# A change to a kernel

A Trainium2 kernel in raw Bass. Each change is traced through the code before it is run; then its result is given, and at the end why.

## The inputs

From the reference program:

~~~python
kernel_name = 'mk_gnn_preln_d1_gnn_r8_f757e2'
_drawn_inputs = setup_inputs
def setup_inputs(seed: int=0):
    np.random.seed(seed)
    _w = jnp.asarray
    def _rec_inputs():
        import jax
        import jax.numpy as jnp
        _gk = jax.random.key(seed)
        x = -0.0005121 + 1.001 * jax.random.normal(jax.random.fold_in(_gk, 1), (6250, 64), jnp.float32)
        src = jax.random.randint(jax.random.fold_in(_gk, 2), (200000,), 0, 6250, jnp.int32)
        dst = jax.random.randint(jax.random.fold_in(_gk, 3), (200000,), 0, 6250, jnp.int32)
        _o = jnp.argsort(dst, stable=True)
        src = src[_o]
        dst = dst[_o]
        node_vec = jax.random.uniform(jax.random.fold_in(_gk, 12), (6250,), jnp.float32, 0.0, 0.999957)
        return (x, src, dst, node_vec)
    x, src, dst, node_vec = _rec_inputs()
    def _L0_gnn_setup():
        import jax, jax.numpy as jnp
        import numpy as np
        N_NODES = 6250
        N_EDGES = 50000
        D_IN = 64
        D_OUT = 64
        G_HID = 128
        F_HID = 64
        HEADS = 4
        NEG_SLOPE = 0.2
        def _lrelu(v):
            return jnp.where(v >= 0, v, NEG_SLOPE * v)
        key = jax.random.key(seed)
        ks = jax.random.split(key, 8)
        x = jax.random.normal(ks[0], (N_NODES, D_IN), dtype=jnp.float32)
        edge_index = jax.random.randint(ks[1], (2, N_EDGES), 0, N_NODES, dtype=jnp.int64)
        pos = jax.random.uniform(ks[2], (N_NODES,), dtype=jnp.float32)
        s = 0.05
        gate_w1 = jax.random.normal(ks[3], (HEADS, F_HID, 2 * D_IN), dtype=jnp.float32) * s
        gate_w2 = jax.random.normal(ks[4], (HEADS, 1, F_HID), dtype=jnp.float32) * s
        msg_w1 = jax.random.normal(ks[5], (HEADS, G_HID, 2 * D_IN), dtype=jnp.float32) * s
        msg_w2 = jax.random.normal(ks[6], (HEADS, D_OUT, G_HID), dtype=jnp.float32) * s
        return {'x': x, 'edge_index': edge_index, 'pos': pos, 'gate_w1': gate_w1, 'gate_w2': gate_w2, 'msg_w1': msg_w1, 'msg_w2': msg_w2}
    _L0_gnn_all = _L0_gnn_setup()
    _L0_gnn_in = {k: v for k, v in _L0_gnn_all.items() if k in ('gate_w1', 'gate_w2', 'msg_w1', 'msg_w2')}
    del _L0_gnn_all
    return {'x': x, 'src': src, 'dst': dst, 'node_vec': node_vec, 'L0_gnn_gate_w1': _L0_gnn_in['gate_w1'], 'L0_gnn_gate_w2': _L0_gnn_in['gate_w2'], 'L0_gnn_msg_w1': _L0_gnn_in['msg_w1'], 'L0_gnn_msg_w2': _L0_gnn_in['msg_w2']}
def setup_inputs(seed=0):
    import zlib
    import numpy as np
    out = dict(_drawn_inputs(seed))
    spreads = {}
    factors = {}
    for name, (base, spread) in spreads.items():
        noise = np.random.default_rng([zlib.crc32(name.encode()), seed]).standard_normal(out[name].shape)
        drawn = base * np.exp(spread * noise) if base else spread * noise
        out[name] = jnp.asarray(drawn.astype(out[name].dtype))
    for name, factor in factors.items():
        out[name] = (out[name] * factor).astype(out[name].dtype)
    return out
~~~

## The kernel

This version passes the check below. Parts that the changes do not touch are left out, as marked.

~~~python
from contextlib import ExitStack
import concourse.bass as bass
from concourse import mybir
F32 = mybir.dt.float32
F16 = mybir.dt.float16
BF16 = mybir.dt.bfloat16
I32 = mybir.dt.int32
ALU = mybir.AluOpType
ACT = mybir.ActivationFunctionType
AX = mybir.AxisListType
RMAX = bass.bass_isa.ReduceOp.max
P = 128
NEG_SLOPE = 0.2
EPS = 1e-5
GROUP = 256
TILES = GROUP // P
SLOTS = 6
BATCH = 8
H_SCALE = 256.0
PAD_KEY = 255
def gnn_preln_kernel(nc, x, src, dst, node_vec, gate_w1, gate_w2, msg_w1, msg_w2, out):
    N, D = x.shape
    E = src.shape[0]
    HEADS, G_HID, _ = msg_w1.shape
    F_HID = gate_w1.shape[1]
    assert D == 64 and G_HID == P and F_HID == 64 and HEADS == 4
    BLOCKS = -(-N // P)
    LAST = N - (BLOCKS - 1) * P
    BUCKETS = BLOCKS + 1
    NJ = -(-E // P)
    NJ += -NJ % (2 * BATCH)
    FULL = E // NJ
    REST = E - FULL * NJ
    GROUPS = (P * NJ + BUCKETS * (GROUP - 1)) // GROUP
    GROUPS += -GROUPS % SLOTS
    BODIES = GROUPS // SLOTS
    T = GROUPS * TILES
    TC = -(-T // P)
    HID_CHUNKS = (HEADS * F_HID + HEADS * G_HID) // P
    PAIRS = HID_CHUNKS // 2
    VALS = HEADS * D
    VROW = VALS + HEADS + 1
    HROW = D + 1
    assert FULL == P - 1 and BUCKETS <= F_HID and D * 2 == P
    key_d = nc.dram_tensor("key_d", [P, T], I32).ap()
    key_flat = key_d.rearrange("p (t o) -> (p t) o", o=1)
    place_d = nc.dram_tensor("place_d", [TC * P, P], BF16).ap()
    place_flat = place_d.rearrange("t p -> (t p)")
    node_d = nc.dram_tensor("node_d", [BUCKETS * P, HROW], F32).ap()
    with ExitStack() as ctx:
        def sb(name, shape, dt):
            return ctx.enter_context(nc.sbuf_tensor(name, shape, dt))
        def ps(name, shape, dt=F32):
            return ctx.enter_context(nc.psum_tensor(name, shape, dt))
        def sem(name):
            return ctx.enter_context(nc.semaphore(name))
# ... lines 57 to 59 left out
        before = sb("before", [P, P], F32)
# ... lines 61 to 65 left out
        xs = sb("xs", [P, BLOCKS, D], F32)
# ... lines 67 to 69 left out
        stat = sb("stat", [P, 6, BLOCKS], F32)
        pos_rows = sb("pos_rows", [64, P], F32)
        w1 = sb("w1", [P, HID_CHUNKS, P], F32)
        w1_hi = sb("w1_hi", [P, HID_CHUNKS, P], F16)
        w1_lo = sb("w1_lo", [P, HID_CHUNKS, P], F16)
        w2 = sb("w2", [P, 2, P], F32)
        w2t = sb("w2t", [P, HEADS, D], F32)
        gw2 = sb("gw2", [P, 2, HEADS], F32)
        gw2s = sb("gw2s", [P, 2, HEADS], F32)
        wmax = sb("wmax", [P, 6], F32)
        wexp = sb("wexp", [P, 3], I32)
        acc = sb("acc", [P, BUCKETS, VROW], F32)
        work = acc[:, :, :].rearrange("p b r -> p (b r)")[:, 0:8 * NJ].rearrange("p (k j) -> p k j", j=NJ)
        h32 = work[:, 6:8, :].rearrange("p k j -> p (k j)")[:, 0:BLOCKS * D].rearrange("p (b d) -> p b d", d=D)
# ... lines 84 to 113 left out
        place_bc = sb("place_bc", [P, SLOTS, GROUP], BF16)
        hblk = sb("hblk", [P, SLOTS, D], F32)
        pick = sb("pick", [P, 2, GROUP], F16)
        feat = sb("feat", [P, 2, 2, GROUP], F16)
        hidden = sb("hidden", [P, 2, PAIRS, 2, GROUP], F32)
        alpha = sb("alpha", [P, 2, TILES, HEADS], F32)
        expa = sb("expa", [P, 2, TILES, HEADS], F32)
        hid_s = sb("hid_s", [P, PAIRS, 2, GROUP], F32)
        alpha_s = sb("alpha_s", [P, TILES, HEADS], F32)
        beta_s = sb("beta_s", [P, TILES, VALS], F32)
        beta = sb("beta", [P, 2, TILES, VALS], F32)
        vals = sb("vals", [P, 2, TILES, VROW], F32)
        leave = sb("leave", [P, 2, TILES, P], F32)
        inv = sb("inv", [P, 3, BLOCKS, HEADS], F32)
        empty = sb("empty", [P, BLOCKS], F32)
        ps_a = [ps(f"ps_a{c}", [P, 2, GROUP]) for c in range(PAIRS)]
        ps_x = ps("ps_x", [P, 2, GROUP])
        ps_b = ps("ps_b", [P, TILES, VALS])
        ps_g = ps("ps_g", [P, 512])[:, 0:TILES * HEADS].rearrange("p (t h) -> p t h", h=HEADS)
        ps_s = ps("ps_s", [P, 512])[:, 0:VROW]
        ps_t = ps("ps_t", [P, 8, P], BF16)
        ps_pos = ps_b[:, :, :].rearrange("p t v -> p (t v)")[:, 0:64]
        ps_a_flat = [ps_a[c][:, :, :].rearrange("p a g -> p (a g)") for c in range(PAIRS)]
        ps_w = [ps_a[c][:, 0, :].rearrange("p (a e) -> p a e", a=2) for c in range(PAIRS)]
        s_const = sem("s_const")
# ... lines 139 to 146 left out
        s_wt = sem("s_wt")
        s_wmax = sem("s_wmax")
        s_wmaxa = sem("s_wmaxa")
        s_wcopy = sem("s_wcopy")
        s_node = sem("s_node")
        s_nout = sem("s_nout")
        s_blk = sem("s_blk")
        s_bias = sem("s_bias")
# ... lines 155 to 179 left out
        s_feat = sem("s_feat")
        s_l1 = sem("s_l1")
        s_hid = sem("s_hid")
        s_gate = sem("s_gate")
        s_hids = sem("s_hids")
        s_alphas = sem("s_alphas")
        s_betas = sem("s_betas")
        s_alpha = sem("s_alpha")
        s_expa = sem("s_expa")
        s_l2 = sem("s_l2")
        s_beta = sem("s_beta")
        s_wgt = sem("s_wgt")
        s_vals = sem("s_vals")
# ... lines 193 to 199 left out
        N_CONST = 11
        N_XIN = 4
        N_WIN = 6
        @block.sync
        def _(sp):
            sp.wait_ge(s_pre, 5)
            sp.dma_start(src_i[0:FULL, :], src[0:FULL * NJ].rearrange("(p j) -> p j", j=NJ)).then_inc(s_ein, 16)
            sp.dma_start(src_i[FULL:FULL + 1, 0:REST], src[FULL * NJ:E].rearrange("(p j) -> p j", p=1)).then_inc(s_ein, 16)
            sp.dma_start(dst_i[0:FULL, :], dst[0:FULL * NJ].rearrange("(p j) -> p j", j=NJ)).then_inc(s_ein, 16)
            sp.dma_start(dst_i[FULL:FULL + 1, 0:REST], dst[FULL * NJ:E].rearrange("(p j) -> p j", p=1)).then_inc(s_ein, 16)
            sp.dma_start(xs[:, 0:BLOCKS - 1, :],
                         x[0:(BLOCKS - 1) * P, :].rearrange("(b p) d -> p b d", p=P)).then_inc(s_xin, 16)
            sp.dma_start(xs[0:LAST, BLOCKS - 1, :], x[(BLOCKS - 1) * P:N, :]).then_inc(s_xin, 16)
            sp.dma_start(pos_rows[0:BLOCKS - 1, :],
                         node_vec[0:(BLOCKS - 1) * P].rearrange("(b p) -> b p", p=P)).then_inc(s_xin, 16)
            sp.dma_start(pos_rows[BLOCKS - 1:BLOCKS, 0:LAST],
                         node_vec[(BLOCKS - 1) * P:N].rearrange("(b p) -> b p", b=1)).then_inc(s_xin, 16)
            sp.dma_start(w1[:, 0:2, :], gate_w1.rearrange("(c a) f e -> (a f) c e", a=2)).then_inc(s_win, 16)
            sp.dma_start(w1[:, 2:2 + HEADS, :], msg_w1.rearrange("h f e -> f h e")).then_inc(s_win, 16)
            for h in range(HEADS):
                sp.dma_start(w2[(h % 2) * D:(h % 2 + 1) * D, h // 2, :], msg_w2[h, :, :]).then_inc(s_win, 16)
            sp.dma_start(key_d, skey[:, :]).then_inc(s_pad, 16)
            sp.wait_ge(s_node, 1)
            sp.dma_start(node_d.rearrange("(b p) r -> p b r", p=P), node[:, :, :]).then_inc(s_nout, 16)
            for u in range(2):
                sp.wait_ge(s_scat[u], 16 * NJ // 2)
            sp.dma_start(skey[:, :], key_d).then_inc(s_skey, 16)
            sp.wait_ge(s_ptc, 2)
            sp.dma_start(place_d.rearrange("(a t) p -> t a p", t=P), place_t[:, :, :]).then_inc(s_pout, 16)
            sp.wait_ge(s_pout, 16)
            sp.wait_ge(s_nout, 16)
            sp.wait_ge(s_blkrow, 1)
            def load(g, i, u):
                blk = sp.value_load(blk_row[0:1, bass.ds(g, 1)], min_val=0, max_val=BLOCKS)
                if i is not None:
                    sp.wait_ge(s_x, SLOTS * i + u - SLOTS + 1)
                    sp.wait_ge(s_pick, SLOTS * i + u - SLOTS + 1)
                sp.dma_start(hblk[:, u, :], node_d[bass.ds(blk * P, P), 0:D]).then_inc(s_in[u], 16)
                sp.dma_start(place_bc[:, u, :],
                             place_flat[bass.ds(g * GROUP, GROUP)].rearrange("(o n) -> o n", o=1)
                             .to_broadcast([P, GROUP])).then_inc(s_in[u], 16)
            for u in range(SLOTS):
                load(u, None, u)
            with sp.Fori(1, BODIES) as i:
                for u in range(SLOTS):
                    load(i * SLOTS + u, i, u)
            sp.wait_ge(s_final, 1)
            sp.dma_start(out[0:(BLOCKS - 1) * P, :].rearrange("(b p) d -> p b d", p=P),
                         xc[:, 0:BLOCKS - 1, :]).then_inc(s_out, 16)
            sp.dma_start(out[(BLOCKS - 1) * P:N, :], xc[0:LAST, BLOCKS - 1, :]).then_inc(s_out, 16)
            sp.wait_ge(s_out, 32)
        @block.gpsimd
        def _(pool):
# ... lines 253 to 269 left out
            pool.tensor_copy(ident_b[:, :], ident[:, :]).then_inc(s_const, 1)
            pool.memset(rank[:, :], 0.0).then_inc(s_const, 1)
            pool.wait_ge(s_wmax, 1)
            pool.partition_all_reduce(wmax[:, 1:2], wmax[:, 0:1], P, RMAX).then_inc(s_wmaxa, 1)
            pool.wait_ge(s_const, N_CONST)
            pool.wait_ge(s_picked, 1)
            pool.tensor_tensor(rank[:, :], rank[:, :], picked[:, 0, :], ALU.add).then_inc(s_rank, 1)
# ... lines 277 to 310 left out
            def weigh(g, s):
                pool.wait_ge(s_wgt, g + 1)
                pool.wait_ge(s_beta, g + 1)
                pool.tensor_tensor(vals[:, s, :, 0:VALS].rearrange("p t (h d) -> p t h d", d=D),
                                   beta[:, s, :, :].rearrange("p t (h d) -> p t h d", d=D),
                                   vals[:, s, :, VALS:VALS + HEADS].unsqueeze(3).to_broadcast([P, TILES, HEADS, D]),
                                   ALU.mult).then_inc(s_vals, 1)
            def step(i, u, last=False):
                g = i * SLOTS + u
                if u == 0:
                    if not (isinstance(i, int) and i == 0):
                        gather(g + SLOTS - 1, i, SLOTS - 1)
                elif not last:
                    gather(g + SLOTS - 1, i + 1, u - 1)
                weigh(g, u % 2)
# ... lines 326 to 335 left out
        def _(act):
            act.wait_ge(s_pre, 5)
            for h in range(HEADS):
                act.dma_start(gw2[(h % 2) * F_HID:(h % 2 + 1) * F_HID, h // 2, h:h + 1],
                              gate_w2[h, :, :].rearrange("o f -> f o")).then_inc(s_win, 16)
            act.wait_ge(s_var, 1)
            act.activation(stat[:, 3, :], stat[:, 2, :], ACT.Sqrt).then_inc(s_std, 1)
# ... lines 343 to 348 left out
                act.wait_ge(s_bias, b)
                act.activation(sign_out[:, :], blk_b[:, :], ACT.Sign, bias=bias[:, 0:1],
                               accum_out=sign_sum[:, bass.ds(b, 1)]).then_inc(s_sign, 1)
            def scaled(g, c):
                act.wait_ge(s_l1, g * PAIRS + c + 1)
                if not (isinstance(g, int) and g < 1):
                    act.wait_ge(s_hid, g * PAIRS + (c - PAIRS + 1))
                act.activation(hid_s[:, c, :, :], ps_a[c][:, :, :], ACT.Copy, scale=NEG_SLOPE).then_inc(s_hids, 1)
            def copy_feat(g, s):
                act.wait_ge(s_x, g + 1)
                act.activation(feat[:, s, :, :], ps_x[:, :, :], ACT.Copy).then_inc(s_feat, 1)
            def step(g, s, left=3):
                early = isinstance(g, int) and g < 2
                if left > 2:
                    copy_feat(g + 2, s)
                if left > 1:
                    for c in range(PAIRS):
                        scaled(g + 1, c)
                act.wait_ge(s_gate, g + 1)
                if not (isinstance(g, int) and g < 1):
                    act.wait_ge(s_alpha, g)
                act.activation(alpha_s[:, :, :], ps_g[:, :, :], ACT.Copy, scale=NEG_SLOPE).then_inc(s_alphas, 1)
                act.wait_ge(s_alpha, g + 1)
                if not early:
                    act.wait_ge(s_wgt, g - 1)
                act.activation(expa[:, s, :, :], alpha[:, s, :, :], ACT.Exp).then_inc(s_expa, 1)
                act.wait_ge(s_l2, g + 1)
                if not (isinstance(g, int) and g < 1):
                    act.wait_ge(s_beta, g)
                act.activation(beta_s[:, :, :], ps_b[:, :, :], ACT.Copy, scale=NEG_SLOPE).then_inc(s_betas, 1)
            copy_feat(0, 0)
            copy_feat(1, 1)
            for c in range(PAIRS):
                scaled(0, c)
            for u in range(SLOTS):
                step(u, u % 2)
            with act.Fori(1, BODIES - 1) as i:
                for u in range(SLOTS):
                    step(i * SLOTS + u, u % 2)
            for u in range(SLOTS):
                step((BODIES - 1) * SLOTS + u, u % 2, left=SLOTS - u)
        @block.vector
        def _(dve):
            chain = [0]
            def link(ins):
                chain[0] += 1
                ins.then_inc(s_v, 1)
                dve.wait_ge(s_v, chain[0])
            dve.memset(src_i[96:P, :], BLOCKS * P).then_inc(s_pre, 1)
            dve.memset(dst_i[96:P, :], 0).then_inc(s_pre, 1)
            dve.memset(xs[:, BLOCKS - 1, :], 0.0).then_inc(s_pre, 1)
            dve.memset(gw2[:, :, :], 0.0)
            dve.memset(pos_rows[:, :], 0.0).then_inc(s_pre, 1)
            dve.memset(skey[:, :], PAD_KEY).then_inc(s_pre, 1)
            dve.memset(ones_b[:, :], 1.0)
# ... lines 404 to 420 left out
            dve.tensor_scalar(stat[:, 2, :], stat[:, 0, :], 1.0 / D, EPS, ALU.mult, ALU.add).then_inc(s_var, 1)
            dve.wait_ge(s_std, 1)
            link(dve.reciprocal(stat[:, 4, :], stat[:, 3, :]))
            link(dve.tensor_scalar(stat[:, 5, :], stat[:, 4, :], H_SCALE, None, ALU.mult))
            link(dve.tensor_tensor(xc[:, :, :], xc[:, :, :],
                                   stat[:, 5, :].unsqueeze(2).to_broadcast([P, BLOCKS, D]), ALU.mult))
            link(dve.tensor_scalar(h32[:, :, :], xc[:, :, :], 0.0, None, ALU.max))
            link(dve.tensor_copy(node_h[:, :, 0:D], h32[:, :, :]))
            link(dve.tensor_tensor(node_h[:, :, D:2 * D], h32[:, :, :], node_h[:, :, 0:D], ALU.subtract))
            dve.wait_ge(s_wt, 1)
            dve.tensor_copy(node[:, 0:BLOCKS, D:HROW].rearrange("p b o -> p (b o)"),
                            ps_pos[:, 0:BLOCKS]).then_inc(s_node, 1)
            dve.wait_ge(s_win, 16 * (N_WIN + HEADS))
            link(dve.tensor_reduce(wmax[:, 2:3], w1[:, :, :].rearrange("p c e -> p (c e)"), AX.X, ALU.max))
            link(dve.tensor_reduce(wmax[:, 3:4], w1[:, :, :].rearrange("p c e -> p (c e)"), AX.X, ALU.min))
            link(dve.tensor_scalar(wmax[:, 4:5], wmax[:, 3:4], -1.0, 1e-30, ALU.mult, ALU.max))
            dve.tensor_tensor(wmax[:, 0:1], wmax[:, 2:3], wmax[:, 4:5], ALU.max).then_inc(s_wmax, 1)
            dve.wait_ge(s_wmaxa, 1)
            link(dve.tensor_scalar(wexp[:, 0:1], wmax[:, 1:2].bitcast(I32), 23, None, ALU.logical_shift_right))
            link(dve.tensor_scalar(wexp[:, 1:2], wexp[:, 0:1], -1.0, 264.0, ALU.mult, ALU.add))
            link(dve.tensor_scalar(wexp[:, 2:3], wexp[:, 0:1], -10.0, None, ALU.add))
            link(dve.tensor_scalar(wexp[:, 1:3], wexp[:, 1:3], 23, None, ALU.logical_shift_left))
            scale = wexp[:, 1:2].bitcast(F32)
            unscale = wexp[:, 2:3].bitcast(F32)
            dve.wait_ge(s_wt, 1 + PAIRS)
            for c in range(PAIRS):
                link(dve.tensor_scalar(w1[:, 2 * c:2 * c + 2, :], ps_w[c], scale, None, ALU.mult))
            link(dve.tensor_copy(w1_hi[:, :, :], w1[:, :, :]))
            link(dve.tensor_tensor(w1_lo[:, :, :], w1[:, :, :], w1_hi[:, :, :], ALU.subtract))
            dve.wait_ge(s_wt, 5)
            link(dve.tensor_scalar(w2t[:, :, :], ps_x[:, 0, :].rearrange("p (h d) -> p h d", d=D),
                                   unscale, 1.0 / H_SCALE, ALU.mult, ALU.mult))
            dve.tensor_scalar(gw2s[:, :, :], gw2[:, :, :], unscale, 1.0 / H_SCALE,
                              ALU.mult, ALU.mult).then_inc(s_wcopy, 1)
            dve.wait_ge(s_sign, BUCKETS)
            link(dve.memset(sign_sum[:, BUCKETS:BUCKETS + 1], -float(NJ)))
            link(dve.tensor_tensor(count[:, :], sign_sum[:, 0:BUCKETS], sign_sum[:, 1:BUCKETS + 1], ALU.subtract))
# ... lines 458 to 515 left out
            def compare(g, i, u):
                dve.wait_ge(s_in[u], (i + 1) * 32)
                if not (isinstance(g, int) and g < 2):
                    dve.wait_ge(s_x, g - 1)
                dve.tensor_scalar(pick[:, u % 2, :], place_bc[:, u, :], iota_col[:, 0:1], None,
                                  ALU.is_equal).then_inc(s_pick, 1)
            def leaky(g, s, c):
                dve.wait_ge(s_hids, g * PAIRS + c + 1)
                dve.tensor_tensor(hidden[:, s, c, :, :], ps_a[c][:, :, :], hid_s[:, c, :, :], ALU.max).then_inc(s_hid, 1)
            def add_up(g, blk):
                dve.wait_ge(s_seg, g + 1)
                if isinstance(g, int) and g < 1:
                    dve.wait_ge(s_clear, 1)
                else:
                    dve.wait_ge(s_acc, g)
                row = acc[:, bass.ds(blk, 1), :].rearrange("p b r -> p (b r)")
                dve.tensor_tensor(row, row, ps_s[:, :], ALU.add).then_inc(s_acc, 1)
            def step(i, u, left=4):
                g = i * SLOTS + u
                s = u % 2
                early = isinstance(g, int) and g < 2
                if not early:
                    blk = dve.value_load(blk_row[0:1, bass.ds(g - 2, 1)], min_val=0, max_val=BLOCKS)
                if left > 3:
                    compare(g + 3, i + (u + 3) // SLOTS, (u + 3) % SLOTS)
                if left > 1:
                    leaky(g + 1, 1 - s, 0)
                if not early:
                    dve.wait_ge(s_seg, g - 1)
                dve.tensor_tensor(leave[:, s, :, :], iota_row[:, :].unsqueeze(1).to_broadcast([P, TILES, P]),
                                  splace[:, bass.ds(g * TILES, TILES)].unsqueeze(2).to_broadcast([P, TILES, P]),
                                  ALU.is_equal).then_inc(s_leave, 1)
                if not early:
                    add_up(g - 2, blk)
                if left > 1:
                    leaky(g + 1, 1 - s, 1)
                    leaky(g + 1, 1 - s, 2)
                dve.wait_ge(s_alphas, g + 1)
                dve.tensor_tensor(alpha[:, s, :, :], ps_g[:, :, :], alpha_s[:, :, :], ALU.max).then_inc(s_alpha, 1)
                dve.wait_ge(s_expa, g + 1)
                dve.tensor_tensor(vals[:, s, :, VALS:VALS + HEADS], expa[:, s, :, :],
                                  rows[:, u, :, D:HROW].to_broadcast([P, TILES, HEADS]),
                                  ALU.mult).then_inc(s_wgt, 1)
                dve.wait_ge(s_betas, g + 1)
                if not early:
                    dve.wait_ge(s_vals, g - 1)
                dve.tensor_tensor(beta[:, s, :, :], ps_b[:, :, :], beta_s[:, :, :], ALU.max).then_inc(s_beta, 1)
            for g in range(3):
                compare(g, 0, g)
            for c in range(PAIRS):
                leaky(0, 0, c)
            for u in range(SLOTS):
                step(0, u)
            with dve.Fori(1, BODIES - 1) as i:
# ... lines 570 to 572 left out
                step(BODIES - 1, u, left=SLOTS - u)
            for g in range(GROUPS - 2, GROUPS):
                add_up(g, dve.value_load(blk_row[0:1, g:g + 1], min_val=0, max_val=BLOCKS))
            dve.wait_ge(s_acc, GROUPS)
            sums = acc[:, 0:BLOCKS, VALS:VALS + HEADS]
            link(dve.tensor_scalar(empty[:, :], acc[:, 0:BLOCKS, VROW - 1:VROW].rearrange("p b o -> p (b o)"),
                                   0.0, None, ALU.is_equal))
# ... lines 580 to 588 left out
                                       acc[:, 0:BLOCKS, (h + 1) * D:(h + 2) * D], ALU.add))
            link(dve.tensor_tensor(xc[:, :, :], acc[:, 0:BLOCKS, 0:D], acc[:, 0:BLOCKS, 2 * D:3 * D], ALU.add))
            dve.scalar_tensor_tensor(xc[:, :, :].rearrange("p b d -> p (b d)"), xc[:, :, :].rearrange("p b d -> p (b d)"),
                                     1.0 / HEADS, xs[:, :, :].rearrange("p b d -> p (b d)"),
                                     ALU.mult, ALU.add).then_inc(s_final, 1)
        @block.tensor
        def _(pe):
# ... lines 596 to 603 left out
            for k in range(2):
                last = pe.transpose(ps_x[:, 0, k * P:(k + 1) * P], w2[:, k, :], ident[:, :])
            last.then_inc(s_wt, 1)
            pe.wait_ge(s_count, 1)
            pe.matmul(ps_s[:, 0:BUCKETS], before[:, :], count[:, :], start=True, stop=True)
            pe.matmul(ps_s[:, BUCKETS:2 * BUCKETS], ones[:, :], count[:, :], start=True, stop=True).then_inc(s_pref, 1)
            pe.wait_ge(s_past, 1)
# ... lines 611 to 632 left out
                        last = pe.matmul(ps_x[D:P, part, t * P:(t + 1) * P], rows[:, u, t, 0:D].bitcast(F16)[:, cols], ident_h[:, :],
                                         start=True, stop=True)
                last.then_inc(s_x, 1)
            def layer1(g, s):
                pe.wait_ge(s_feat, g + 1)
                for c in range(PAIRS):
                    if not (isinstance(g, int) and g < 1):
                        pe.wait_ge(s_hid, g * PAIRS + (c - PAIRS + 1))
                    for k in range(2):
                        o = ps_a[c][:, k, :]
                        pe.matmul(o, w1_hi[:, 2 * c + k, :], feat[:, s, 0, :], start=True, stop=False)
                        pe.matmul(o, w1_hi[:, 2 * c + k, :], feat[:, s, 1, :], start=False, stop=False)
                        last = pe.matmul(o, w1_lo[:, 2 * c + k, :], feat[:, s, 0, :], start=False, stop=True)
                    last.then_inc(s_l1, 1)
            def layer2(g, s):
                pe.wait_ge(s_hid, g * PAIRS + 1)
                if not (isinstance(g, int) and g < 1):
                    pe.wait_ge(s_alpha, g)
                for t in range(TILES):
                    for k in range(2):
                        last = pe.matmul(ps_g[:, t, :], hidden[:, s, 0, k, t * P:(t + 1) * P], gw2s[:, k, :],
                                         start=(k == 0), stop=(k == 1))
                last.then_inc(s_gate, 1)
                if not (isinstance(g, int) and g < 1):
                    pe.wait_ge(s_beta, g)
                for h in range(HEADS):
                    if h % 2 == 0:
                        pe.wait_ge(s_hid, g * PAIRS + (h // 2 + 2))
                    for t in range(TILES):
                        last = pe.matmul(ps_b[:, t, h * D:(h + 1) * D],
                                         hidden[:, s, 1 + h // 2, h % 2, t * P:(t + 1) * P], w2t[:, h, :],
                                         start=True, stop=True)
                last.then_inc(s_l2, 1)
            def segment(g, s):
                pe.wait_ge(s_leave, g + 1)
                pe.wait_ge(s_vals, g + 1)
                if not (isinstance(g, int) and g < 1):
                    pe.wait_ge(s_acc, g)
                for t in range(TILES):
                    last = pe.matmul(ps_s[:, :], leave[:, s, t, :], vals[:, s, t, :],
                                     start=(t == 0), stop=(t == TILES - 1))
                last.then_inc(s_seg, 1)
            def step(i, u, left=3):
                g = i * SLOTS + u
                if left > 2:
                    features(g + 2, i + (u + 2) // SLOTS, (u + 2) % SLOTS)
                if left > 1:
                    layer1(g + 1, (u + 1) % 2)
                layer2(g, u % 2)
                if not (isinstance(g, int) and g < 1):
                    segment(g - 1, (u - 1) % 2)
            pe.wait_ge(s_wcopy, 1)
# ... lines 685 to 695 left out
_INS = ['x', 'src', 'dst', 'node_vec', 'L0_gnn_gate_w1', 'L0_gnn_gate_w2', 'L0_gnn_msg_w1', 'L0_gnn_msg_w2']
_OUTS = [((6250, 64), 'float32')]
def kernel(**inputs):
# ... lines 699 to 704 left out
    for name in _INS:
        a = _np.ascontiguousarray(inputs[name])
        arrays[f"in_{name}_dram"] = a
        args.append(nc.dram_tensor(f"in_{name}_dram", a.shape, _mybir.dt.from_np(a.dtype), kind="ExternalInput").ap())
    for i, (shape, dtype) in enumerate(_OUTS):
        dt = _mybir.dt.from_np(_np.dtype(dtype))
        args.append(nc.dram_tensor(f"out_{i}_dram", shape, dt, kind="ExternalOutput").ap())
# ... lines 712 to 716 left out
~~~

## The check

Each version is built for the chip and then run in the instruction-level simulator with its race detector on. The run must end, and the outputs must be finite and agree with the reference within bounds. A version can fail by a data race, a semaphore race, a deadlock, NaN or inf, wrong values, a read of memory that it has not written, or a refusal by the build. The simulator fills memory that was never written with NaN and refuses most reads of bytes that still belong to an earlier tile.

## Change 1, to the kernel above

~~~diff
--- before.py
+++ after.py
@@ -16,7 +16,6 @@
 TILES = GROUP // P
 SLOTS = 6
 BATCH = 8
-H_SCALE = 256.0
 PAD_KEY = 255
 def gnn_preln_kernel(nc, x, src, dst, node_vec, gate_w1, gate_w2, msg_w1, msg_w2, out):
     N, D = x.shape
@@ -73,11 +72,19 @@
         w1_hi = sb("w1_hi", [P, HID_CHUNKS, P], F16)
         w1_lo = sb("w1_lo", [P, HID_CHUNKS, P], F16)
         w2 = sb("w2", [P, 2, P], F32)
-        w2t = sb("w2t", [P, HEADS, D], F32)
-        gw2 = sb("gw2", [P, 2, HEADS], F32)
-        gw2s = sb("gw2s", [P, 2, HEADS], F32)
-        wmax = sb("wmax", [P, 6], F32)
-        wexp = sb("wexp", [P, 3], I32)
+        w2t = sb("w2t", [P, VALS + 2 * HEADS], F32)
+        w2_hi = sb("w2_hi", [P, VALS + 2 * HEADS], F16)
+        w2_lo = sb("w2_lo", [P, VALS + 2 * HEADS], F16)
+        lin = sb("lin", [P, VALS + HEADS], F32)
+        lin_hi = sb("lin_hi", [P, VALS + HEADS], F16)
+        lin_lo = sb("lin_lo", [P, VALS + HEADS], F16)
+        w_top = sb("w_top", [P, 3], F32)
+        w_low = sb("w_low", [P, 3], F32)
+        w_abs = sb("w_abs", [P, 3], F32)
+        w_all = sb("w_all", [P, 3], F32)
+        w_exp = sb("w_exp", [P, 3], I32)
+        w_expf = sb("w_expf", [P, 3], F32)
+        power = sb("power", [P, 7], I32)
         acc = sb("acc", [P, BUCKETS, VROW], F32)
         work = acc[:, :, :].rearrange("p b r -> p (b r)")[:, 0:8 * NJ].rearrange("p (k j) -> p k j", j=NJ)
         h32 = work[:, 6:8, :].rearrange("p k j -> p (k j)")[:, 0:BLOCKS * D].rearrange("p (b d) -> p b d", d=D)
@@ -114,11 +121,11 @@
         place_bc = sb("place_bc", [P, SLOTS, GROUP], BF16)
         hblk = sb("hblk", [P, SLOTS, D], F32)
         pick = sb("pick", [P, 2, GROUP], F16)
-        feat = sb("feat", [P, 2, 2, GROUP], F16)
-        hidden = sb("hidden", [P, 2, PAIRS, 2, GROUP], F32)
+        feat = sb("feat", [P, 3, 2, GROUP], F16)
+        hid_hi = sb("hid_hi", [P, 2, PAIRS, 2, GROUP], F16)
         alpha = sb("alpha", [P, 2, TILES, HEADS], F32)
         expa = sb("expa", [P, 2, TILES, HEADS], F32)
-        hid_s = sb("hid_s", [P, PAIRS, 2, GROUP], F32)
+        hid_lo = sb("hid_lo", [P, 2, PAIRS, 2, GROUP], F16)
         alpha_s = sb("alpha_s", [P, TILES, HEADS], F32)
         beta_s = sb("beta_s", [P, TILES, VALS], F32)
         beta = sb("beta", [P, 2, TILES, VALS], F32)
@@ -128,11 +135,11 @@
         empty = sb("empty", [P, BLOCKS], F32)
         ps_a = [ps(f"ps_a{c}", [P, 2, GROUP]) for c in range(PAIRS)]
         ps_x = ps("ps_x", [P, 2, GROUP])
-        ps_b = ps("ps_b", [P, TILES, VALS])
-        ps_g = ps("ps_g", [P, 512])[:, 0:TILES * HEADS].rearrange("p (t h) -> p t h", h=HEADS)
+        ps_b = ps("ps_b", [P, TILES, 512])
+        ps_m, ps_g = ps_b[:, :, 0:VALS], ps_b[:, :, VALS:VALS + HEADS]
         ps_s = ps("ps_s", [P, 512])[:, 0:VROW]
         ps_t = ps("ps_t", [P, 8, P], BF16)
-        ps_pos = ps_b[:, :, :].rearrange("p t v -> p (t v)")[:, 0:64]
+        ps_pos = ps_b[:, 0, 0:64]
         ps_a_flat = [ps_a[c][:, :, :].rearrange("p a g -> p (a g)") for c in range(PAIRS)]
         ps_w = [ps_a[c][:, 0, :].rearrange("p (a e) -> p a e", a=2) for c in range(PAIRS)]
         s_const = sem("s_const")
@@ -148,6 +155,7 @@
         s_wmax = sem("s_wmax")
         s_wmaxa = sem("s_wmaxa")
         s_wcopy = sem("s_wcopy")
+        s_lin = sem("s_lin")
         s_node = sem("s_node")
         s_nout = sem("s_nout")
         s_blk = sem("s_blk")
@@ -270,7 +278,7 @@
             pool.tensor_copy(ident_b[:, :], ident[:, :]).then_inc(s_const, 1)
             pool.memset(rank[:, :], 0.0).then_inc(s_const, 1)
             pool.wait_ge(s_wmax, 1)
-            pool.partition_all_reduce(wmax[:, 1:2], wmax[:, 0:1], P, RMAX).then_inc(s_wmaxa, 1)
+            pool.partition_all_reduce(w_all[:, :], w_abs[:, :], P, RMAX).then_inc(s_wmaxa, 1)
             pool.wait_ge(s_const, N_CONST)
             pool.wait_ge(s_picked, 1)
             pool.tensor_tensor(rank[:, :], rank[:, :], picked[:, 0, :], ALU.add).then_inc(s_rank, 1)
@@ -336,7 +344,8 @@
         def _(act):
             act.wait_ge(s_pre, 5)
             for h in range(HEADS):
-                act.dma_start(gw2[(h % 2) * F_HID:(h % 2 + 1) * F_HID, h // 2, h:h + 1],
+                act.dma_start(w2t[(h % 2) * F_HID:(h % 2 + 1) * F_HID,
+                                  VALS + h // 2 * HEADS + h:VALS + h // 2 * HEADS + h + 1],
                               gate_w2[h, :, :].rearrange("o f -> f o")).then_inc(s_win, 16)
             act.wait_ge(s_var, 1)
             act.activation(stat[:, 3, :], stat[:, 2, :], ACT.Sqrt).then_inc(s_std, 1)
@@ -349,44 +358,44 @@
                 act.wait_ge(s_bias, b)
                 act.activation(sign_out[:, :], blk_b[:, :], ACT.Sign, bias=bias[:, 0:1],
                                accum_out=sign_sum[:, bass.ds(b, 1)]).then_inc(s_sign, 1)
-            def scaled(g, c):
+            def relu(g, s, c):
                 act.wait_ge(s_l1, g * PAIRS + c + 1)
-                if not (isinstance(g, int) and g < 1):
-                    act.wait_ge(s_hid, g * PAIRS + (c - PAIRS + 1))
-                act.activation(hid_s[:, c, :, :], ps_a[c][:, :, :], ACT.Copy, scale=NEG_SLOPE).then_inc(s_hids, 1)
+                act.activation(hid_hi[:, s, c, :, :], ps_a[c][:, :, :], ACT.Relu).then_inc(s_hids, 1)
             def copy_feat(g, s):
                 act.wait_ge(s_x, g + 1)
                 act.activation(feat[:, s, :, :], ps_x[:, :, :], ACT.Copy).then_inc(s_feat, 1)
-            def step(g, s, left=3):
+            def step(g, u, left=3):
                 early = isinstance(g, int) and g < 2
+                s = u % 2
                 if left > 2:
-                    copy_feat(g + 2, s)
+                    copy_feat(g + 2, (u + 2) % 3)
                 if left > 1:
                     for c in range(PAIRS):
-                        scaled(g + 1, c)
+                        relu(g + 1, 1 - s, c)
                 act.wait_ge(s_gate, g + 1)
                 if not (isinstance(g, int) and g < 1):
                     act.wait_ge(s_alpha, g)
-                act.activation(alpha_s[:, :, :], ps_g[:, :, :], ACT.Copy, scale=NEG_SLOPE).then_inc(s_alphas, 1)
+                act.activation(alpha_s[:, :, :], ps_g, ACT.Copy, scale=NEG_SLOPE).then_inc(s_alphas, 1)
                 act.wait_ge(s_alpha, g + 1)
                 if not early:
                     act.wait_ge(s_wgt, g - 1)
-                act.activation(expa[:, s, :, :], alpha[:, s, :, :], ACT.Exp).then_inc(s_expa, 1)
+                act.activation(expa[:, s, :, :], alpha[:, s, :, :], ACT.Exp,
+                               scale=power[:, 6:7].bitcast(F32)).then_inc(s_expa, 1)
                 act.wait_ge(s_l2, g + 1)
                 if not (isinstance(g, int) and g < 1):
                     act.wait_ge(s_beta, g)
-                act.activation(beta_s[:, :, :], ps_b[:, :, :], ACT.Copy, scale=NEG_SLOPE).then_inc(s_betas, 1)
+                act.activation(beta_s[:, :, :], ps_m, ACT.Copy, scale=NEG_SLOPE).then_inc(s_betas, 1)
             copy_feat(0, 0)
             copy_feat(1, 1)
             for c in range(PAIRS):
-                scaled(0, c)
-            for u in range(SLOTS):
-                step(u, u % 2)
+                relu(0, 0, c)
+            for u in range(SLOTS):
+                step(u, u)
             with act.Fori(1, BODIES - 1) as i:
                 for u in range(SLOTS):
-                    step(i * SLOTS + u, u % 2)
-            for u in range(SLOTS):
-                step((BODIES - 1) * SLOTS + u, u % 2, left=SLOTS - u)
+                    step(i * SLOTS + u, u)
+            for u in range(SLOTS):
+                step((BODIES - 1) * SLOTS + u, u, left=SLOTS - u)
         @block.vector
         def _(dve):
             chain = [0]
@@ -397,7 +406,7 @@
             dve.memset(src_i[96:P, :], BLOCKS * P).then_inc(s_pre, 1)
             dve.memset(dst_i[96:P, :], 0).then_inc(s_pre, 1)
             dve.memset(xs[:, BLOCKS - 1, :], 0.0).then_inc(s_pre, 1)
-            dve.memset(gw2[:, :, :], 0.0)
+            dve.memset(w2t[:, VALS:], 0.0)
             dve.memset(pos_rows[:, :], 0.0).then_inc(s_pre, 1)
             dve.memset(skey[:, :], PAD_KEY).then_inc(s_pre, 1)
             dve.memset(ones_b[:, :], 1.0)
@@ -421,37 +430,48 @@
             dve.tensor_scalar(stat[:, 2, :], stat[:, 0, :], 1.0 / D, EPS, ALU.mult, ALU.add).then_inc(s_var, 1)
             dve.wait_ge(s_std, 1)
             link(dve.reciprocal(stat[:, 4, :], stat[:, 3, :]))
-            link(dve.tensor_scalar(stat[:, 5, :], stat[:, 4, :], H_SCALE, None, ALU.mult))
             link(dve.tensor_tensor(xc[:, :, :], xc[:, :, :],
-                                   stat[:, 5, :].unsqueeze(2).to_broadcast([P, BLOCKS, D]), ALU.mult))
+                                   stat[:, 4, :].unsqueeze(2).to_broadcast([P, BLOCKS, D]), ALU.mult))
             link(dve.tensor_scalar(h32[:, :, :], xc[:, :, :], 0.0, None, ALU.max))
             link(dve.tensor_copy(node_h[:, :, 0:D], h32[:, :, :]))
             link(dve.tensor_tensor(node_h[:, :, D:2 * D], h32[:, :, :], node_h[:, :, 0:D], ALU.subtract))
             dve.wait_ge(s_wt, 1)
             dve.tensor_copy(node[:, 0:BLOCKS, D:HROW].rearrange("p b o -> p (b o)"),
                             ps_pos[:, 0:BLOCKS]).then_inc(s_node, 1)
+            dve.wait_ge(s_wt, 2 + PAIRS)
+            link(dve.tensor_copy(w2t[:, 0:VALS], ps_x[:, 0, :]))
             dve.wait_ge(s_win, 16 * (N_WIN + HEADS))
-            link(dve.tensor_reduce(wmax[:, 2:3], w1[:, :, :].rearrange("p c e -> p (c e)"), AX.X, ALU.max))
-            link(dve.tensor_reduce(wmax[:, 3:4], w1[:, :, :].rearrange("p c e -> p (c e)"), AX.X, ALU.min))
-            link(dve.tensor_scalar(wmax[:, 4:5], wmax[:, 3:4], -1.0, 1e-30, ALU.mult, ALU.max))
-            dve.tensor_tensor(wmax[:, 0:1], wmax[:, 2:3], wmax[:, 4:5], ALU.max).then_inc(s_wmax, 1)
+            parts = (w1[:, :, :].rearrange("p c e -> p (c e)"), w2t[:, 0:VALS], w2t[:, VALS:])
+            for k, w in enumerate(parts):
+                dve.tensor_reduce(w_low[:, k:k + 1], w, AX.X, ALU.min)
+                last = dve.tensor_reduce(w_top[:, k:k + 1], w, AX.X, ALU.max)
+            link(last)
+            link(dve.tensor_scalar(w_low[:, :], w_low[:, :], -1.0, 1e-17, ALU.mult, ALU.max))
+            dve.tensor_tensor(w_abs[:, :], w_top[:, :], w_low[:, :], ALU.max).then_inc(s_wmax, 1)
             dve.wait_ge(s_wmaxa, 1)
-            link(dve.tensor_scalar(wexp[:, 0:1], wmax[:, 1:2].bitcast(I32), 23, None, ALU.logical_shift_right))
-            link(dve.tensor_scalar(wexp[:, 1:2], wexp[:, 0:1], -1.0, 264.0, ALU.mult, ALU.add))
-            link(dve.tensor_scalar(wexp[:, 2:3], wexp[:, 0:1], -10.0, None, ALU.add))
-            link(dve.tensor_scalar(wexp[:, 1:3], wexp[:, 1:3], 23, None, ALU.logical_shift_left))
-            scale = wexp[:, 1:2].bitcast(F32)
-            unscale = wexp[:, 2:3].bitcast(F32)
-            dve.wait_ge(s_wt, 1 + PAIRS)
+            link(dve.tensor_scalar(w_exp[:, :], w_all[:, :].bitcast(I32), 23, None, ALU.logical_shift_right))
+            link(dve.tensor_copy(w_expf[:, :], w_exp[:, :]))
+            e1 = w_expf[:, 0:1]
+            dve.tensor_scalar(power[:, 0:1], e1, -1.0, 134.0 + 127, ALU.mult, ALU.add)
+            dve.tensor_scalar(power[:, 1:3], w_expf[:, 1:3], -1.0, 128.0 + 127, ALU.mult, ALU.add)
+            link(dve.tensor_scalar(power[:, 5:7], w_expf[:, 1:3], e1, -(134.0 + 128 - 127), ALU.add, ALU.add))
+            link(dve.tensor_scalar(power[:, 3:5], power[:, 5:7], -1.0, 254.0, ALU.mult, ALU.add))
+            link(dve.tensor_scalar(power[:, :], power[:, :], 23, None, ALU.logical_shift_left))
+            pw = power[:, :].bitcast(F32)
             for c in range(PAIRS):
-                link(dve.tensor_scalar(w1[:, 2 * c:2 * c + 2, :], ps_w[c], scale, None, ALU.mult))
-            link(dve.tensor_copy(w1_hi[:, :, :], w1[:, :, :]))
-            link(dve.tensor_tensor(w1_lo[:, :, :], w1[:, :, :], w1_hi[:, :, :], ALU.subtract))
-            dve.wait_ge(s_wt, 5)
-            link(dve.tensor_scalar(w2t[:, :, :], ps_x[:, 0, :].rearrange("p (h d) -> p h d", d=D),
-                                   unscale, 1.0 / H_SCALE, ALU.mult, ALU.mult))
-            dve.tensor_scalar(gw2s[:, :, :], gw2[:, :, :], unscale, 1.0 / H_SCALE,
-                              ALU.mult, ALU.mult).then_inc(s_wcopy, 1)
+                link(dve.tensor_scalar(w1_hi[:, 2 * c:2 * c + 2, :], ps_w[c], pw[:, 0:1], None, ALU.mult))
+                link(dve.scalar_tensor_tensor(w1_lo[:, 2 * c:2 * c + 2, :], ps_w[c], pw[:, 0:1],
+                                              w1_hi[:, 2 * c:2 * c + 2, :], ALU.mult, ALU.subtract))
+            dve.wait_ge(s_lin, 1)
+            ends = ((0, VALS), (VALS, VALS + HEADS))
+            for k, (a, b) in enumerate(ends):
+                link(dve.tensor_scalar(lin[:, a:b], ps_b[:, 0, a:b], pw[:, 3 + k:4 + k], NEG_SLOPE, ALU.mult, ALU.mult))
+            link(dve.tensor_copy(lin_hi[:, :], lin[:, :]))
+            link(dve.tensor_tensor(lin_lo[:, :], lin[:, :], lin_hi[:, :], ALU.subtract))
+            for k, (a, b) in enumerate(((0, VALS), (VALS, VALS + 2 * HEADS))):
+                link(dve.tensor_scalar(w2t[:, a:b], w2t[:, a:b], pw[:, 1 + k:2 + k], 1.0 - NEG_SLOPE, ALU.mult, ALU.mult))
+            link(dve.tensor_copy(w2_hi[:, :], w2t[:, :]))
+            dve.tensor_tensor(w2_lo[:, :], w2t[:, :], w2_hi[:, :], ALU.subtract).then_inc(s_wcopy, 1)
             dve.wait_ge(s_sign, BUCKETS)
             link(dve.memset(sign_sum[:, BUCKETS:BUCKETS + 1], -float(NJ)))
             link(dve.tensor_tensor(count[:, :], sign_sum[:, 0:BUCKETS], sign_sum[:, 1:BUCKETS + 1], ALU.subtract))
@@ -519,9 +539,11 @@
                     dve.wait_ge(s_x, g - 1)
                 dve.tensor_scalar(pick[:, u % 2, :], place_bc[:, u, :], iota_col[:, 0:1], None,
                                   ALU.is_equal).then_inc(s_pick, 1)
-            def leaky(g, s, c):
+            def relu_low(g, s, c):
                 dve.wait_ge(s_hids, g * PAIRS + c + 1)
-                dve.tensor_tensor(hidden[:, s, c, :, :], ps_a[c][:, :, :], hid_s[:, c, :, :], ALU.max).then_inc(s_hid, 1)
+                dve.scalar_tensor_tensor(hid_lo[:, s, c, :, :].rearrange("p a g -> p (a g)"), ps_a_flat[c], 0.0,
+                                         hid_hi[:, s, c, :, :].rearrange("p a g -> p (a g)"),
+                                         ALU.max, ALU.subtract).then_inc(s_hid, 1)
             def add_up(g, blk):
                 dve.wait_ge(s_seg, g + 1)
                 if isinstance(g, int) and g < 1:
@@ -539,7 +561,7 @@
                 if left > 3:
                     compare(g + 3, i + (u + 3) // SLOTS, (u + 3) % SLOTS)
                 if left > 1:
-                    leaky(g + 1, 1 - s, 0)
+                    relu_low(g + 1, 1 - s, 0)
                 if not early:
                     dve.wait_ge(s_seg, g - 1)
                 dve.tensor_tensor(leave[:, s, :, :], iota_row[:, :].unsqueeze(1).to_broadcast([P, TILES, P]),
@@ -548,10 +570,10 @@
                 if not early:
                     add_up(g - 2, blk)
                 if left > 1:
-                    leaky(g + 1, 1 - s, 1)
-                    leaky(g + 1, 1 - s, 2)
+                    relu_low(g + 1, 1 - s, 1)
+                    relu_low(g + 1, 1 - s, 2)
                 dve.wait_ge(s_alphas, g + 1)
-                dve.tensor_tensor(alpha[:, s, :, :], ps_g[:, :, :], alpha_s[:, :, :], ALU.max).then_inc(s_alpha, 1)
+                dve.tensor_tensor(alpha[:, s, :, :], ps_g, alpha_s[:, :, :], ALU.max).then_inc(s_alpha, 1)
                 dve.wait_ge(s_expa, g + 1)
                 dve.tensor_tensor(vals[:, s, :, VALS:VALS + HEADS], expa[:, s, :, :],
                                   rows[:, u, :, D:HROW].to_broadcast([P, TILES, HEADS]),
@@ -559,11 +581,11 @@
                 dve.wait_ge(s_betas, g + 1)
                 if not early:
                     dve.wait_ge(s_vals, g - 1)
-                dve.tensor_tensor(beta[:, s, :, :], ps_b[:, :, :], beta_s[:, :, :], ALU.max).then_inc(s_beta, 1)
+                dve.tensor_tensor(beta[:, s, :, :], ps_m, beta_s[:, :, :], ALU.max).then_inc(s_beta, 1)
             for g in range(3):
                 compare(g, 0, g)
             for c in range(PAIRS):
-                leaky(0, 0, c)
+                relu_low(0, 0, c)
             for u in range(SLOTS):
                 step(0, u)
             with dve.Fori(1, BODIES - 1) as i:
@@ -573,6 +595,8 @@
                 step(BODIES - 1, u, left=SLOTS - u)
             for g in range(GROUPS - 2, GROUPS):
                 add_up(g, dve.value_load(blk_row[0:1, g:g + 1], min_val=0, max_val=BLOCKS))
+            mean = stat[:, 0, 0:1]
+            dve.tensor_scalar(mean, power[:, 5:6].bitcast(F32), 1.0 / HEADS, None, ALU.mult)
             dve.wait_ge(s_acc, GROUPS)
             sums = acc[:, 0:BLOCKS, VALS:VALS + HEADS]
             link(dve.tensor_scalar(empty[:, :], acc[:, 0:BLOCKS, VROW - 1:VROW].rearrange("p b o -> p (b o)"),
@@ -589,7 +613,7 @@
                                        acc[:, 0:BLOCKS, (h + 1) * D:(h + 2) * D], ALU.add))
             link(dve.tensor_tensor(xc[:, :, :], acc[:, 0:BLOCKS, 0:D], acc[:, 0:BLOCKS, 2 * D:3 * D], ALU.add))
             dve.scalar_tensor_tensor(xc[:, :, :].rearrange("p b d -> p (b d)"), xc[:, :, :].rearrange("p b d -> p (b d)"),
-                                     1.0 / HEADS, xs[:, :, :].rearrange("p b d -> p (b d)"),
+                                     mean, xs[:, :, :].rearrange("p b d -> p (b d)"),
                                      ALU.mult, ALU.add).then_inc(s_final, 1)
         @block.tensor
         def _(pe):
@@ -604,6 +628,14 @@
             for k in range(2):
                 last = pe.transpose(ps_x[:, 0, k * P:(k + 1) * P], w2[:, k, :], ident[:, :])
             last.then_inc(s_wt, 1)
+            pe.wait_ge(s_wmax, 1)
+            for h in range(HEADS):
+                pe.matmul(ps_b[:, 0, h * D:(h + 1) * D], w1[:, 2 + h, :], w2t[:, h * D:(h + 1) * D],
+                          start=True, stop=True)
+            for k in range(2):
+                last = pe.matmul(ps_b[:, 0, VALS:VALS + HEADS], w1[:, k, :],
+                                 w2t[:, VALS + k * HEADS:VALS + (k + 1) * HEADS], start=(k == 0), stop=(k == 1))
+            last.then_inc(s_lin, 1)
             pe.wait_ge(s_count, 1)
             pe.matmul(ps_s[:, 0:BUCKETS], before[:, :], count[:, :], start=True, stop=True)
             pe.matmul(ps_s[:, BUCKETS:2 * BUCKETS], ones[:, :], count[:, :], start=True, stop=True).then_inc(s_pref, 1)
@@ -633,35 +665,46 @@
                         last = pe.matmul(ps_x[D:P, part, t * P:(t + 1) * P], rows[:, u, t, 0:D].bitcast(F16)[:, cols], ident_h[:, :],
                                          start=True, stop=True)
                 last.then_inc(s_x, 1)
-            def layer1(g, s):
+            def layer1(g, f):
                 pe.wait_ge(s_feat, g + 1)
                 for c in range(PAIRS):
                     if not (isinstance(g, int) and g < 1):
                         pe.wait_ge(s_hid, g * PAIRS + (c - PAIRS + 1))
                     for k in range(2):
                         o = ps_a[c][:, k, :]
-                        pe.matmul(o, w1_hi[:, 2 * c + k, :], feat[:, s, 0, :], start=True, stop=False)
-                        pe.matmul(o, w1_hi[:, 2 * c + k, :], feat[:, s, 1, :], start=False, stop=False)
-                        last = pe.matmul(o, w1_lo[:, 2 * c + k, :], feat[:, s, 0, :], start=False, stop=True)
+                        pe.matmul(o, w1_hi[:, 2 * c + k, :], feat[:, f, 0, :], start=True, stop=False)
+                        pe.matmul(o, w1_hi[:, 2 * c + k, :], feat[:, f, 1, :], start=False, stop=False)
+                        last = pe.matmul(o, w1_lo[:, 2 * c + k, :], feat[:, f, 0, :], start=False, stop=True)
                     last.then_inc(s_l1, 1)
-            def layer2(g, s):
-                pe.wait_ge(s_hid, g * PAIRS + 1)
-                if not (isinstance(g, int) and g < 1):
-                    pe.wait_ge(s_alpha, g)
-                for t in range(TILES):
-                    for k in range(2):
-                        last = pe.matmul(ps_g[:, t, :], hidden[:, s, 0, k, t * P:(t + 1) * P], gw2s[:, k, :],
-                                         start=(k == 0), stop=(k == 1))
-                last.then_inc(s_gate, 1)
+            def split(o, x_hi, x_lo, w, a, b, stop=False):
+                hi, lo = w
+                pe.matmul(o, x_hi, hi[:, a:b], start=False, stop=False, skip_group_check=True)
+                pe.matmul(o, x_hi, lo[:, a:b], start=False, stop=False, skip_group_check=True)
+                return pe.matmul(o, x_lo, hi[:, a:b], start=False, stop=stop, skip_group_check=True)
+            def layer2(g, s, f):
                 if not (isinstance(g, int) and g < 1):
                     pe.wait_ge(s_beta, g)
+                for t in range(TILES):
+                    o = ps_b[:, t, 0:VALS + HEADS]
+                    cols = slice(t * P, (t + 1) * P)
+                    pe.matmul(o, feat[:, f, 0, cols], lin_hi[:, :], start=True, stop=False, skip_group_check=True)
+                    pe.matmul(o, feat[:, f, 0, cols], lin_lo[:, :], start=False, stop=False, skip_group_check=True)
+                    pe.matmul(o, feat[:, f, 1, cols], lin_hi[:, :], start=False, stop=False, skip_group_check=True)
+                pe.wait_ge(s_hid, g * PAIRS + 1)
+                for t in range(TILES):
+                    cols = slice(t * P, (t + 1) * P)
+                    for k in range(2):
+                        last = split(ps_b[:, t, VALS:VALS + HEADS], hid_hi[:, s, 0, k, cols], hid_lo[:, s, 0, k, cols],
+                                     (w2_hi, w2_lo), VALS + k * HEADS, VALS + (k + 1) * HEADS)
+                last.then_inc(s_gate, 1)
                 for h in range(HEADS):
                     if h % 2 == 0:
                         pe.wait_ge(s_hid, g * PAIRS + (h // 2 + 2))
                     for t in range(TILES):
-                        last = pe.matmul(ps_b[:, t, h * D:(h + 1) * D],
-                                         hidden[:, s, 1 + h // 2, h % 2, t * P:(t + 1) * P], w2t[:, h, :],
-                                         start=True, stop=True)
+                        cols = slice(t * P, (t + 1) * P)
+                        last = split(ps_b[:, t, h * D:(h + 1) * D], hid_hi[:, s, 1 + h // 2, h % 2, cols],
+                                     hid_lo[:, s, 1 + h // 2, h % 2, cols], (w2_hi, w2_lo), h * D, (h + 1) * D,
+                                     stop=(h == HEADS - 1))
                 last.then_inc(s_l2, 1)
             def segment(g, s):
                 pe.wait_ge(s_leave, g + 1)
@@ -677,8 +720,8 @@
                 if left > 2:
                     features(g + 2, i + (u + 2) // SLOTS, (u + 2) % SLOTS)
                 if left > 1:
-                    layer1(g + 1, (u + 1) % 2)
-                layer2(g, u % 2)
+                    layer1(g + 1, (u + 1) % 3)
+                layer2(g, u % 2, u % 3)
                 if not (isinstance(g, int) and g < 1):
                     segment(g - 1, (u - 1) % 2)
             pe.wait_ge(s_wcopy, 1)
~~~

### Trace

1. Hunks in order.
   - `H_SCALE` goes.
   - `w2t` becomes [P, 264] and holds the gate weights too. New: `w2_hi/lo`, `lin*`, `w_top/low/abs/all`, `w_exp`, `w_expf`, `power`.
   - `feat` has 3 slots. `hidden` and `hid_s` become `hid_hi` and `hid_lo` (F16).
   - `ps_b` becomes [P, 2, 512]. `ps_m` and `ps_g` are views of it, and `ps_pos` is re-pointed.
   - `s_lin` is new. Pool's reduce takes 3 columns. The gate DMA writes into `w2t`.
   - ACT: `relu` replaces `scaled`, feat is mod 3, Exp gets a pointer scale.
   - DVE: new scaling setup, `relu_low`, `mean`.
   - PE: lin matmuls, `split`, a new `layer2`.

2. PSUM space. `ps_a` takes 3 banks, `ps_x` 1, `ps_b` now 2 × 512 × 4 B = 2 banks, `ps_s` 1, and `ps_t` 8 × 128 × 2 B = 1. The total is 8, as before (the old `ps_g` bank is gone). In SBUF, 18432 B of hidden buffers becomes 12288 B, `feat` adds 1024 B, and the weight buffers add a few KiB. No growth of concern.

3. Setup, `w2t`. `dve.memset(w2t[:, VALS:], 0.0)` precedes the `s_pre` increments, and ACT's DMAs wait `s_pre` 5. Columns 0:VALS come from `ps_x` after `s_wt` reaches 2 + 3 = 5, which is the increment following the `w2` transposes. The reductions wait `s_win`. All columns are written before being read.

4. Setup, `lin`. PE waits `s_wmax` 1, which DVE raises after `w2t` is full and after the `ps_pos` copy, so overwriting `ps_b[:, 0, 0:64]` is safe. DVE waits `s_lin` before reading `ps_b` and before rescaling `w2t`. Each start=True clears the bank's bits but not its data, and each head's region is a single matmul. The gate pair at 256:260 is start then accumulate, with nothing between. No cycle appears: PE needs `s_wmax`, pool needs `s_wmax`, DVE then needs `s_wmaxa` and `s_lin`.

5. Do the powers agree? `power[0]` carries exponent 134−e1 and `power[1:3]` carries 128−e2, a product of 262−e1−e2. `power[5:7]` holds e1+e2−135, unbiased e1+e2−262, the inverse. `power[3:5]` = 254 minus that, unbiased 262−e1−e2. Linear and ReLU terms therefore share a scale, and 0.2x + 0.8·relu(x) is the leaky ReLU. With weights near 0.05 scaled to a maximum of 128..256, hidden values are in the hundreds to low thousands, below the F16 limit. Exp and `mean` undo the scale. Values look right.

6. Is `hid_hi` overwritten early? ACT's `relu(g+1, 1-s, c)` writes the slot of group g−1. ACT passed `act.wait_ge(s_l2, g)` in step g−1, after layer2(g−1) read it. For g=2, slot 1 belongs to group 1 and `s_l2` ≥ 2 was met. `relu_low` waits `s_hids`, so it follows. This closes for the last trip too.

7. `feat` mod 3: `copy_feat(g+2, (u+2)%3)` overwrites group g−1, whose last reader layer2(g−1) ended before `s_l2` = g. SLOTS = 6 is a multiple of 3, so u%3 holds in every body. The first `layer1` call lies in omitted lines; slot 0 suits both numberings.

8. Accumulation in `ps_b`. For each t the first matmul has start=True over columns 0:260 of its own bank, setting those bits; everything afterward is start=False and adds. Bits of the other bank are untouched. The values accumulate as meant.

9. Who touches the banks of `ps_b` after `s_gate`? In `layer2`, `last.then_inc(s_gate, 1)` follows the gate matmuls, then PE goes on to `pe.wait_ge(s_hid, g * PAIRS + (h // 2 + 2))` and writes `ps_b[:, t, h*D:(h+1)*D]`. Meanwhile ACT, on `act.wait_ge(s_gate, g + 1)`, reads `ps_g`, that is `ps_b[:, :, 256:260]` on all 128 partitions of both banks. DVE follows, reading `ps_g` on `s_alphas`.

10. Does any wait keep them apart? Take g=10. PE needs `s_hid` ≥ 32 and 33. Those are relu_low(10,·,1) and (10,·,2), issued in DVE's step 9, before DVE's step-10 alpha. PE may have both the moment it raises `s_gate` to 11. ACT's read starts at the same value. PE's 4 × 2 × 3 message matmuls have no wait on `s_alphas` or `s_alpha`; its wait on `s_beta` g sits before the first matmul and concerns group 9. Group 0 is alike: DVE runs all three `relu_low(0, 0, c)` before step 0.

11. Do disjoint columns save it? Columns 0:256 and 256:260 do not overlap in bytes, but they are in one 2 KiB bank per t. The Trainium skill's PSUM page says a TensorE write and a ScalarE or VectorE access to one bank × quadrant at once raises a collision even at disjoint columns, with wrong reads, and that the guard should be by bank. Previously `ps_g` had a bank of its own, so the early `s_gate` was harmless; the merge removed that. The overlap is open in every group.

12. Other places. After `s_l2`, ACT reads `ps_m`, then DVE on `s_betas`, and PE's next writes wait `s_beta`: ordered. `relu` and `relu_low` on `ps_a` are ordered by `s_hids`, and layer1 waits `s_hid`. `mean` is written many linked operations before its use.

13. Weighing: arithmetic, slots and waits on SBUF close. The open fault is the message matmuls into both `ps_b` banks against the ACT and DVE reads of `ps_g`, met already at group 0 with nothing ordering them. The forecast is a PSUM bank conflict reported as a data race; the residual doubt is whether the detector judges by bank or by bytes.

Verdict before the run: it fails with a data race (chance of passing: 24 in 100).

### Result

The version failed with a data race.

~~~text
PsumBankConflict: PSUM bank conflict (core 0): Activation READ(ps_b) and the earlier PE WRITE(ps_b) both use PSUM bank 4, partitions 0-31, and nothing orders them: the earlier instruction is PE instruction #126 and engine Activation is only synchronized with PE instructions through #105.
Prior Instruction I-2453 :  PE Matmult out=[dt.float32@ps_b_set+192:[[1024, 128], [1, 64]]] in=[dt.float16@w2_hi_set+192:[[264, 128], [1, 64]], dt.float16@hid_lo_set+1280:[[3072, 128], [1, 128]]] start_tensor_calc=False stop_tensor_calc=True tile_size=(128, 128) tile_position=(0, 0) 
Current Instruction I-869 : ACT Activation wait:S[s_gate]>=1 out=[dt.float32@alpha_s_set:[[8, 128], [1, 8]]] in=[dt.float32@ps_b_set+256:[[1024, 128], [512, 2], [1, 4]], 0, 0.2, 0] func=ActivationFunctionType.Copy  update:S[s_alphas]++1
~~~

## Trying a fix

Steps 9 to 11 found this. PE's `Matmult` at `ps_b_set+192` is the head-3 message product for t=0; Activation's read at `ps_b_set+256` on `S[s_gate]>=1` is `ps_g` of group 0. PE #105 carries that increment and #126 follows it. Both readers must wait for the whole group.

~~~diff
--- before.py
+++ after.py
@@ -373,5 +373,5 @@
                     for c in range(PAIRS):
                         relu(g + 1, 1 - s, c)
-                act.wait_ge(s_gate, g + 1)
+                act.wait_ge(s_l2, g + 1)
                 if not (isinstance(g, int) and g < 1):
                     act.wait_ge(s_alpha, g)
@@ -697,5 +697,4 @@
                         last = split(ps_b[:, t, VALS:VALS + HEADS], hid_hi[:, s, 0, k, cols], hid_lo[:, s, 0, k, cols],
                                      (w2_hi, w2_lo), VALS + k * HEADS, VALS + (k + 1) * HEADS)
-                last.then_inc(s_gate, 1)
                 for h in range(HEADS):
                     if h % 2 == 0:
~~~

`s_l2` follows the last write to both banks, and the next `layer2` waits `s_beta`, raised after ACT's and DVE's reads of `ps_g` and `ps_m`. `layer2(g)` needs only `s_hid` and the earlier `s_beta`, so no cycle arises. Slot reuse still rests on `s_l2`. No space changes. The remaining risk is a fault hidden until now: a group check on columns whose matmuls never carry `stop=True`, or the rescaled F16 arithmetic. Chance of passing: 82 in 100.

The patched version passed the check.

The run confirms that ordering the reads by `s_l2` clears the conflict and that the missing `stop=True` raises no complaint; the patched version was not run on a chip. It is a cure that keeps the merged banks. "Both readers must wait for the whole group" is too strong: a PE wait on `s_alpha` g + 1 before the message matmuls would order them too. Given up is the overlap of ACT's and DVE's gate work with those matmuls.

## Why change 1 failed

The deciding rule is in the message and in the Trainium skill's PSUM page: accesses by two engines to one bank and quadrant need an order between them, even at disjoint columns. Before the change `ps_g` had a bank of its own, so an early `s_gate` was harmless. By that page a chip would be harmed if the accesses overlap in time: an error and wrong read data (not run).

The trace in hindsight. The forecast was right. Steps 9 to 11 decided it, and the first run met the fault at group 0, as step 10 expected ("Group 0 is alike").

Step 3 is false in "precedes the `s_pre` increments": three of the five come before that memset and two after. The closing holds, since ACT waits for 5.

Step 5's hidden range, "hundreds to low thousands", is an estimate; the patched version passed the value check. Step 7 leaned on the first `layer1` call, which is left out.

The result settles step 13's doubt: the detector judges by bank. Step 13's account of the DVE read is likely right too, but the message names only ACT. The patched version orders both reads after `s_l2`.

To carry over. When a change moves two PSUM results into one bank, check every pair of accesses that two different engines make to that bank in the same quadrant, whichever result each one touches. Each pair needs an order in one direction or the other: the reader of one result may wait for the last TensorE write of the other, or every TensorE write that it does not wait for may wait for the reader. Disjoint columns do not separate them.
